# A change to a kernel

A Trainium2 kernel in Tile for eight cores. Each change is traced through the code before it is run; then its result is given, and at the end why.

## The inputs

From the reference program:

~~~python
kernel_name = 'mk_cond_resid_d2_seqx_r4_c0d4d3'
_drawn_inputs = setup_float32
def setup_float32(seed: int=0):
    np.random.seed(seed)
    _w = jnp.asarray
    def _rec_inputs():
        import jax
        import jax.numpy as jnp
        _rk = jax.random.key(0)
        x = -0.0003929 + 0.9999 * jax.random.normal(jax.random.fold_in(_rk, 1), (64, 64, 256), jnp.float32)
        _lenS = 64 - jax.random.randint(jax.random.fold_in(_rk, 7), (64,), 0, max(1, 64 // 4) + 1, jnp.int32)
        _lenS2 = 64 - jax.random.randint(jax.random.fold_in(_rk, 8), (64,), 0, max(1, 64 // 4) + 1, jnp.int32)
        cond_1024 = 0.00782532 + 1.00527 * jax.random.normal(jax.random.fold_in(_rk, 11), (64, 256), jnp.float32)
        return (x, cond_1024)
    x, cond_1024 = _rec_inputs()
    def _L0_cond_setup():
        import jax, jax.numpy as jnp
        import numpy as np
        EPS = 1e-08
        key = jax.random.key(0)
        ks = jax.random.split(key, 8)
        B, S, D, H = (8, 512, 256, 256)
        scale = 1.0 / np.sqrt(D)
        return {'input_seq': jax.random.normal(ks[0], (B, S, D), dtype=jnp.float32), 'initial_hidden': jax.random.normal(ks[1], (B, H), dtype=jnp.float32), 'W_f': jax.random.normal(ks[2], (H, D), dtype=jnp.float32) * scale, 'b_f': jnp.zeros((H,), dtype=jnp.float32), 'W_i': jax.random.normal(ks[3], (H, D), dtype=jnp.float32) * scale, 'b_i': jnp.zeros((H,), dtype=jnp.float32), 'W_h': jax.random.normal(ks[4], (H, D), dtype=jnp.float32) * scale, 'b_h': jnp.zeros((H,), dtype=jnp.float32)}
    _L0_cond_all = _L0_cond_setup()
    _L0_cond_in = {k: v for k, v in _L0_cond_all.items() if k in ('W_f', 'b_f', 'W_i', 'b_i', 'W_h', 'b_h')}
    del _L0_cond_all
    def _L1_cond_setup():
        import jax, jax.numpy as jnp
        import numpy as np
        N, T, D, H = (128, 128, 256, 256)
        key = jax.random.key(0)
        k1, k2, k3, k4 = jax.random.split(key, 4)
        x = jax.random.normal(k1, (N, T, D), dtype=jnp.float32)
        h0 = jax.random.normal(k2, (N, H), dtype=jnp.float32)
        Wx = jax.random.normal(k3, (D, H), dtype=jnp.float32) / np.sqrt(D)
        Wh = jax.random.normal(k4, (H, H), dtype=jnp.float32) / np.sqrt(H)
        b = jnp.zeros((H,), dtype=jnp.float32)
        return {'x': x, 'h0': h0, 'Wx': Wx, 'Wh': Wh, 'b': b}
    _L1_cond_all = _L1_cond_setup()
    _L1_cond_in = {k: v for k, v in _L1_cond_all.items() if k in ('Wx', 'Wh', 'b')}
    del _L1_cond_all
    return {'x': x, 'cond_1024': cond_1024, 'L0_cond_W_f': _L0_cond_in['W_f'], 'L0_cond_b_f': _L0_cond_in['b_f'], 'L0_cond_W_i': _L0_cond_in['W_i'], 'L0_cond_b_i': _L0_cond_in['b_i'], 'L0_cond_W_h': _L0_cond_in['W_h'], 'L0_cond_b_h': _L0_cond_in['b_h'], 'L1_cond_Wx': _L1_cond_in['Wx'], 'L1_cond_Wh': _L1_cond_in['Wh'], 'L1_cond_b': _L1_cond_in['b']}
def setup_float32(seed=0):
    import zlib
    import numpy as np
    out = dict(_drawn_inputs(seed))
    spreads = {'L0_cond_b_f': (0.0, 0.8),
     'L0_cond_b_i': (0.0, 0.8),
     'L0_cond_b_h': (0.0, 0.8),
     'L1_cond_b': (0.0, 0.1)}
    factors = {}
    for name, (base, spread) in spreads.items():
        noise = np.random.default_rng([zlib.crc32(name.encode()), seed]).standard_normal(out[name].shape)
        drawn = base * np.exp(spread * noise) if base else spread * noise
        out[name] = jnp.asarray(drawn.astype(out[name].dtype))
    for name, factor in factors.items():
        out[name] = (out[name] * factor).astype(out[name].dtype)
    return out
def setup_inputs():
    return {k: jnp.asarray(v).astype(jnp.bfloat16) for k, v in setup_float32(0).items()}
~~~

## The kernel

This version passes the check below.

~~~python
import concourse.bass as bass
import concourse.tile as tile
from concourse import mybir
BF = mybir.dt.bfloat16
F32 = mybir.dt.float32
AF = mybir.ActivationFunctionType
OP = mybir.AluOpType
ET = mybir.EngineType
EPS = 1e-8
SC = 2.0 ** 104
B = 8
CHUNKS = [(0, 4), (4, 8), (8, 16), (16, 32), (32, 48), (48, 64)]
OUTS = [(0, 16), (16, 32), (32, 48), (48, 56), (56, 61), (61, 64)]
EARLY = 8
def input_shard_spec():
    c = ("core_a", "core_b", "hbm")
    return {"x": (c, None, None), "cond_1024": (c, None)}
def flat(t):
    return t.rearrange("p a b -> p (a b)")
def kernel(tc, ins, outs):
    nc = tc.nc
    out = outs[0]
    x, cond = ins["x"], ins["cond_1024"]
    groups = [list(range(8))]
    with (
        tc.sbuf_pool(name="sb", bufs=1) as sb,
        tc.psum_pool(name="pxp", bufs=2) as pxp,
        tc.psum_pool(name="pw", bufs=2) as pw,
        tc.psum_pool(name="pc", bufs=1) as pc,
        tc.manual_schedule(engines={ET.PE, ET.Activation, ET.DVE, ET.Pool, ET.SP}),
    ):
        T = lambda shape, dt, name: sb.tile(shape, dt, name=name)
        V, A, G, P = nc.vector, nc.scalar, nc.gpsimd, nc.tensor
        def psx(shape, dt, name, tag):
            return pxp.tile(shape, dt, name=name, tag=tag)
        def mm(o, l, r, start, stop):
            P.matmul(o, l, r, start=start, stop=stop, skip_group_check=True)
        x_n = T([128, 4, 256], BF, "x_n")
        w_n = {g: T([128, 2, 256], BF, "wn_" + g) for g in "fih"}
        wx, wh = T([128, 2, 256], BF, "wx"), T([128, 2, 256], BF, "wh")
        cnd = T([8, 256], BF, "cnd")
        bA, bB = T([128, 128], BF, "bA"), T([128, 128], BF, "bB")
        ident, warm = T([128, 128], BF, "ident"), T([128, 128], BF, "warm")
        tiny = T([128, 1], F32, "tiny")
        def ldw(eng, dst, name):
            eng.dma_start(out=dst[:], in_=ins[name][:, :].rearrange("(c p) d -> p c d", p=128))
        def ldb(eng, dst, row, name):
            eng.dma_start(out=dst[row:row + 2, :], in_=ins[name][:].rearrange("(c p) -> c p", p=128))
        V.memset(warm[:], 0.0)
        V.memset(ident[:], 1.0)
        V.memset(bA[:], 0.0)
        V.memset(tiny[:], 0.0)
        V.memset(bB[:], 0.0)
        G.affine_select(out=ident[:], in_=ident[:], compare_op=OP.is_equal, fill=0.0, base=0,
                        pattern=[[-1, 128]], channel_multiplier=1)
        ldb(G, bA, 0, "L0_cond_b_f")
        ldb(G, bA, 2, "L0_cond_b_i")
        xr = x[:, :, :].rearrange("b (h q) d -> (b h) q d", q=4)
        nc.sync.dma_start(out=x_n[:, 0:2, :], in_=xr[:, 0:2, :])
        ldw(A, w_n["f"], "L0_cond_W_f")
        ldw(nc.sync, w_n["i"], "L0_cond_W_i")
        nc.sync.dma_start(out=x_n[:, 2:4, :], in_=xr[:, 2:4, :])
        ldw(nc.sync, w_n["h"], "L0_cond_W_h")
        ldw(nc.sync, wx, "L1_cond_Wx")
        ldw(nc.sync, wh, "L1_cond_Wh")
        G.dma_start(out=cnd[:], in_=cond[:, :])
        ldb(G, bB, 0, "L0_cond_b_h")
        ldb(G, bB, 2, "L1_cond_b")
        A.activation(tiny[:], tiny[:], AF.Sigmoid)
        gpad, dg, pg = (T([128, 145], F32, n) for n in ("gpad", "dg", "pg"))
        V.memset(gpad[:], 0.0)
        V.memset(dg[:], 0.0)
        V.memset(dg[:, 9::9], 1.0)
        pads = {}
        for w in sorted({t1 - t0 + 1 for t0, t1 in CHUNKS}):
            eng = V if w < 17 else G
            pads[w] = d = {"dr": T([128, 16 * w + 1], F32, f"dr{w}"), "mk": T([128, 16, w], F32, f"mk{w}"),
                           "df": T([128, 16, w], F32, f"df{w}"),
                           "wp": T([128, 16, w], F32, f"wp{w}")}
            eng.memset(d["dr"][:], 0.0)
            eng.memset(d["mk"][:], 1.0)
            eng.memset(d["mk"][:, :, 0], 0.0)
            eng.memset(d["df"][:], 0.0)
            eng.memset(d["wp"][:, :, 0], 0.0)
        x1 = T([128, 2, 78, 8], BF, "x1")
        H = T([128, 2, 78, 8], BF, "H")
        G.memset(x1[:, :, 64:78, :], 0.0)
        G.memset(H[:, :, 64:78, :], 0.0)
        wps = pw.tile([128, 128], F32, name="wps", tag="w")
        for i in range(23):
            mm(wps[:], warm[:], warm[:], True, True)
        xT = T([128, 4, 2, 128], BF, "xT")
        wT = {}
        def tx(q, eng):
            ps = psx([128, 2, 128], BF, "xT_ps", "xp1")
            for dc in range(2):
                P.transpose(ps[:, dc, :], x_n[:, q, dc * 128:(dc + 1) * 128], ident[:])
            if eng is A:
                A.copy(xT[:, q], ps[:])
            else:
                V.tensor_copy(xT[:, q], ps[:])
        def tw(g, eng):
            ps = psx([128, 2, 256], BF, "wT_ps", "xp0")
            for hc in range(2):
                for dc in range(2):
                    P.transpose(ps[:, dc, hc * 128:(hc + 1) * 128], w_n[g][:, hc, dc * 128:(dc + 1) * 128], ident[:])
            wT[g] = T([128, 2, 256], BF, "wT_" + g)
            if eng is A:
                A.copy(wT[g][:], ps[:])
            else:
                eng.tensor_copy(wT[g][:], ps[:])
        def rows(g, n, rep):
            return ident[:, g:g + n].unsqueeze(2).to_broadcast([128, n, rep])
        s_all, n_all = T([128, 4, 256], F32, "s_all"), T([128, 4, 256], F32, "n_all")
        sg = T([128, 4, 512], F32, "sg")
        m2, n2 = T([128, 2, 256], F32, "m2"), T([128, 2, 256], F32, "n2")
        m4, n4 = T([128, 16, 16], F32, "m4"), T([128, 16, 16], F32, "n4")
        m8, n8 = T([128, 16, 8], F32, "m8"), T([128, 16, 8], F32, "n8")
        def gates(q):
            gps = pw.tile([128, 4, 128], F32, name="gps", tag="w")
            mm(gps[:], bA[:], rows(0, 4, 128), True, False)
            for gi, g in enumerate("fi"):
                for hc in range(2):
                    for dc in range(2):
                        mm(gps[:, gi * 2 + hc, :], wT[g][:, dc, hc * 128:(hc + 1) * 128], xT[:, q, dc, :], False, dc == 1)
            A.activation(sg[:, q], flat(gps[:]), AF.Sigmoid)
        def fi(q):
            return sg[:, q, 0:256], sg[:, q, 256:512]
        def s_(q):
            fg, ig = fi(q)
            V.scalar_tensor_tensor(s_all[:, q], ig, EPS, fg, OP.add, OP.add)
        def n_(q, eng):
            if eng is G:
                G.tensor_scalar(n_all[:, q], s_all[:, q], EPS, None, OP.mult)
                G.tensor_tensor(n_all[:, q], n_all[:, q], fi(q)[0], OP.add)
            else:
                V.scalar_tensor_tensor(n_all[:, q], s_all[:, q], EPS, fi(q)[0], OP.mult, OP.add)
        def mul(eng, o, a, b):
            eng.tensor_tensor(o, a, b, OP.mult)
        def up(d4, d8):
            V.tensor_copy(d8[:, :, 0:1], d4[:, :, 1:2])
            V.scalar_tensor_tensor(d8[:, :, 1:8], d4[:, :, 2::2], SC, d4[:, :, 3::2], OP.mult, OP.mult)
        def spin(n):
            for _ in range(n):
                mm(wps[:], warm[:], warm[:], True, True)
        tx(0, A)
        tx(1, A)
        tw("f", V)
        spin(2)
        tw("i", V)
        tx(2, V)
        tx(3, V)
        h0_ps = psx([128, 2, 8], BF, "h0_ps", "xp1")
        spin(2)
        gates(0)
        tw("h", A)
        gates(1)
        gates(2)
        gates(3)
        for c in range(2):
            P.transpose(h0_ps[:, c, :], cnd[:, c * 128:(c + 1) * 128], ident[0:8, 0:8])
        h0 = T([128, 2, 8], BF, "h0")
        s_(0)
        n_(0, V)
        s_(1)
        n_(1, G)
        mul(V, m2[:, 0], s_all[:, 0], s_all[:, 1])
        mul(G, n2[:, 0], n_all[:, 0], n_all[:, 1])
        s_(2)
        V.tensor_copy(h0[:], h0_ps[:])
        n_(2, V)
        s_(3)
        mul(V, m2[:, 1], s_all[:, 2], s_all[:, 3])
        n_(3, V)
        mul(V, flat(m4[:]), m2[:, 0], m2[:, 1])
        mul(G, n2[:, 1], n_all[:, 2], n_all[:, 3])
        mul(G, flat(n4[:]), n2[:, 0], n2[:, 1])
        cps = pc.tile([128, 4, 2, 128], F32, name="cps")
        for qq in (0, 2):
            mm(cps[:, qq:qq + 2].rearrange("p q c t -> p c q t"), bB[:], ident[:, 0:2].unsqueeze(2).unsqueeze(3).to_broadcast([128, 2, 2, 128]), True, False)
            for hc in range(2):
                for dc in range(2):
                    mm(cps[:, qq:qq + 2, hc, :], wT["h"][:, dc, hc * 128:(hc + 1) * 128], xT[:, qq:qq + 2, dc, :], False, dc == 1)
        lr = T([128, 64, EARLY], F32, "lr")
        A.activation(lr[:], s_all[:].rearrange("p q (s h) -> p (q s) h", h=16)[:, :, 0:EARLY], AF.Ln)
        rr = T([128, 64, EARLY], F32, "rr")
        for a, b in ((0, 1), (1, EARLY)):
            A.activation(rr[:, :, a:b], lr[:, :, a:b], AF.Exp, scale=-1.0)
        def tv(t, h0_, h1_):
            return t.rearrange("p q (s h) -> p s h q", h=16)[:, :, h0_:h1_, :]
        xTs = xT[:].rearrange("p q c t -> p q (c t)")
        cpv = cps[:].rearrange("p q c t -> p q (c t)")
        x1v = x1[:].rearrange("p c t b -> p c b t")
        pgv = pg[:, 1:145].rearrange("p (s e) -> p s e", e=9)
        PGI = {4: 0, 8: 1, 16: 2, 24: 3, 32: 4, 40: 5, 48: 6, 56: 7, 64: 8}
        st = {"c": flat(h0[:]), "s": None}
        CH = [{} for _ in CHUNKS]
        def q4(t):
            return t.rearrange("p s (h q) -> p s h q", q=4)
        def recip(i):
            t0, t1 = CHUNKS[i]
            a, b = t0 // 4, t1 // 4
            if b > EARLY:
                r = T([128, 16, t1 - t0], F32, f"r{i}")
                V.reciprocal(q4(r[:]), tv(s_all[:], a, b))
                CH[i]["r"] = q4(r[:])
            else:
                CH[i]["r"] = rr[:].rearrange("p (q s) h -> p s h q", q=4)[:, :, a:b, :]
        def afv(i):
            t0, t1 = CHUNKS[i]
            n, a, b = t1 - t0, t0 // 4, t1 // 4
            w = n + 1
            d = CH[i]
            d["af"] = T([128, 16 * w + 1], F32, f"af{i}")
            d["v"] = T([128, 16, n], F32, f"v{i}")
            G.memset(d["af"][:, 0::w], 0.0)
            af4 = d["af"][:, 0:16 * w].rearrange("p (s w) -> p s w", w=w)[:, :, 1:]
            G.tensor_tensor(q4(af4), tv(n_all[:], a, b), d["r"], OP.mult)
            G.tensor_tensor(q4(d["v"][:]), tv(sg[:, :, 256:512], a, b), d["r"], OP.mult)
        def head(i):
            t0, t1 = CHUNKS[i]
            n, a, b = t1 - t0, t0 // 4, t1 // 4
            w = n + 1
            d = CH[i]
            c = pads[w]
            af, v = d["af"], d["v"]
            if i:
                V.tensor_copy(c["df"][:, :, 0], st["c"])
            V.tensor_copy(c["dr"][:, w::w], pgv[:, :, PGI[t1]])
            if i:
                V.tensor_copy(c["wp"][:, :, 0], st["s"])
            pk = T([128, 16 * w + 1], F32, f"pk{i}")
            V.tensor_tensor_scan(pk[:, 16 * w:0:-1], af[:, 16 * w:0:-1], c["dr"][:, 16 * w:0:-1], 0.0, OP.mult, OP.add)
            V.tensor_tensor(q4(v[:]), q4(v[:]), tv(cpv, a, b), OP.mult)
            ch = T([128, 16, w], F32, f"ch{i}")
            V.tensor_tensor_scan(flat(ch[:]), af[:, 0:16 * w], flat(c["df"][:]), 0.0, OP.mult, OP.add)
            st["c"] = ch[:, :, n]
            pk3 = pk[:, 0:16 * w].rearrange("p (s w) -> p s w", w=w)
            V.tensor_tensor(c["wp"][:, :, 1:], v[:], pk3[:, :, 1:], OP.mult)
            xc = T([128, 16, n], F32, f"xc{i}")
            V.tensor_tensor(q4(xc[:]), q4(ch[:, :, 1:]), tv(xTs, a, b), OP.add)
            cw = T([128, 16, w], F32, f"cw{i}")
            V.tensor_tensor_scan(flat(cw[:]), flat(c["mk"][:]), flat(c["wp"][:]), 0.0, OP.mult, OP.add)
            return n, t0, t1, cw, xc
        def tail(i, hd):
            n, t0, t1, cw, xc = hd
            hs = cw[:, :, 1:]
            st["s"] = hs[:, :, n - 1]
            V.tensor_tensor(x1v[:, :, :, t0:t1], hs.rearrange("p (c b) t -> p c b t", b=8), xc[:].rearrange("p (c b) t -> p c b t", b=8), OP.add)
        up(m4, m8)
        recip(0)
        afv(0)
        V.reciprocal(m8[:], m8[:])
        up(n4, n8)
        V.tensor_tensor(gpad[:, 0:144].rearrange("p (s e) -> p s e", e=9)[:, :, 1:], n8[:], m8[:], OP.mult)
        V.tensor_copy(pads[CHUNKS[0][1] + 1]["df"][:, :, 0], st["c"])
        V.tensor_tensor_scan(pg[:, 144:0:-1], gpad[:, 144:0:-1], dg[:, 144:0:-1], 0.0, OP.mult, OP.add)
        tail(0, head(0))
        for i in (1, 2, 3):
            recip(i)
            afv(i)
        xps = {}
        def xp_bias(i, j):
            t0, t1 = CHUNKS[i]
            xps[i, j] = psx([128, t1 - t0, 8], F32, f"xp{j}", f"xp{j}")
            mm(flat(xps[i, j][:]), bB[:], ident[:, 2 + j:3 + j].to_broadcast([128, (t1 - t0) * 8]), True, False)
        def xp_mm(i, j, k):
            t0, t1 = CHUNKS[i]
            mm(flat(xps[i, j][:]), wx[:, k, j * 128:(j + 1) * 128], flat(x1[:, k, t0:t1, :]), False, False)
        prev = [h0[:, 0, :], h0[:, 1, :]]
        fill = {}
        def at(t, f, *a):
            fill.setdefault(t, []).append(lambda: f(*a))
        for i, (t0, t1) in enumerate(CHUNKS[1:], 1):
            at(t0 - 3, xp_bias, i, 0)
            at(t0 - 3, xp_bias, i, 1)
            for k in range(2):
                at(t0 - 2, xp_mm, i, 0, k)
                at(t0 - 1, xp_mm, i, 1, k)
        for j in range(2):
            xp_bias(0, j)
        for j in range(2):
            for k in range(2):
                xp_mm(0, j, k)
        evs = [T([64, u1 - u0, 256], BF, f"ev{i}") for i, (u0, u1) in enumerate(OUTS)]
        cctx = tc.collective(replica_groups=groups, shared_outs=[e[:] for e in evs], sems=len(OUTS))
        ops = {}
        def out_mm(i, c, part):
            u0, u1 = OUTS[i]
            if i not in ops:
                ops[i] = pw.tile([128, 256], F32, name="op", tag="w")
            src = (x1, H)[part]
            e = u1 if u1 < 64 else u0 + 16
            mm(ops[i][0:(e - u0) * 8, c * 128:(c + 1) * 128], flat(src[:, c, u0:e, :]), ident[:], part == 0 and c == 0, part == 1)
        def send(i):
            u0, u1 = OUTS[i]
            m = (u1 - u0) * 8
            mine = T([m, 256], BF, f"mine{i}")
            V.tensor_copy(mine[:], ops[i][0:m, :])
            inc = cc.remote_dma_broadcast_einops(evs[i][:], mine[:], remote_sem=cc.sems[i], repeat="R (t b) f -> S (R b) t f", sizes={"b": 8})
            cc.wait_inc(cc.sems[i], inc, acquire=[evs[i][:]])
            nc.sync.dma_start(out=out[:, u0:u1, :], in_=evs[i][:])
        for i, (u0, u1) in enumerate(OUTS):
            a = min(u1, 62)
            at(a - 1, out_mm, i, 0, 0)
            at(a - 1, out_mm, i, 1, 0)
            at(u1, out_mm, i, 0, 1)
            at(u1, out_mm, i, 1, 1)
            at(u1, send, i)
        cc = None
        for i, (t0, t1) in enumerate(CHUNKS):
            if i + 1 < len(CHUNKS):
                if i + 1 > 3:
                    recip(i + 1)
                    afv(i + 1)
                tail(i + 1, head(i + 1))
            if i == 2:
                cc = cctx.__enter__()
            for t in range(t0, t1):
                for j, k in ((0, 0), (0, 1), (1, 0), (1, 1)):
                    mm(xps[i, j][:, t - t0, :], wh[:, k, j * 128:(j + 1) * 128], prev[k], False, t == t1 - 1 and k == 1)
                for j in range(2):
                    A.activation(H[:, j, t, :], xps[i, j][:, t - t0, :], AF.Tanh)
                prev = [H[:, 0, t, :], H[:, 1, t, :]]
                for f in fill.get(t, ()):
                    f()
        for f in fill[64]:
            f()
        cctx.__exit__(None, None, None)
~~~

## The check

Each version is built for the chip and then run in the instruction-level simulator with its race detector on. The run must end, and the outputs must be finite and agree with the reference within bounds. A version can fail by a data race, a semaphore race, a deadlock, NaN or inf, wrong values, a read of memory that it has not written, or a refusal by the build. The simulator fills memory that was never written with NaN and refuses most reads of bytes that still belong to an earlier tile. Tile gives a tile its slot at its first write; tiles of one tag take their slots in the order in which the code first writes them, while other ready work may be reordered; a deadlock over slots is found when the kernel is built.

## Change 1, to the kernel above

~~~diff
--- before.py
+++ after.py
@@ -86,18 +86,20 @@
         H = T([128, 2, 78, 8], BF, "H")
         G.memset(x1[:, :, 64:78, :], 0.0)
         G.memset(H[:, :, 64:78, :], 0.0)
-        wps = pw.tile([128, 128], F32, name="wps", tag="w")
+        wps = psx([128, 128], F32, "wps", "xp0")
         for i in range(23):
             mm(wps[:], warm[:], warm[:], True, True)
         xT = T([128, 4, 2, 128], BF, "xT")
         wT = {}
+        xps_ = {}
         def tx(q, eng):
             ps = psx([128, 2, 128], BF, "xT_ps", "xp1")
             for dc in range(2):
                 P.transpose(ps[:, dc, :], x_n[:, q, dc * 128:(dc + 1) * 128], ident[:])
+            xps_[q] = ps
             if eng is A:
                 A.copy(xT[:, q], ps[:])
-            else:
+            elif eng is V:
                 V.tensor_copy(xT[:, q], ps[:])
         def tw(g, eng):
             ps = psx([128, 2, 256], BF, "wT_ps", "xp0")
@@ -116,14 +118,19 @@
         m2, n2 = T([128, 2, 256], F32, "m2"), T([128, 2, 256], F32, "n2")
         m4, n4 = T([128, 16, 16], F32, "m4"), T([128, 16, 16], F32, "n4")
         m8, n8 = T([128, 16, 8], F32, "m8"), T([128, 16, 8], F32, "n8")
+        gp = {}
+        def g_bias(q):
+            gp[q] = pw.tile([128, 4, 128], F32, name="gps", tag="w")
+            mm(gp[q][:], bA[:], rows(0, 4, 128), True, False)
+        def g_mm(q, gi):
+            for hc in range(2):
+                for dc in range(2):
+                    mm(gp[q][:, gi * 2 + hc, :], wT["fi"[gi]][:, dc, hc * 128:(hc + 1) * 128], xT[:, q, dc, :], False, dc == 1)
         def gates(q):
-            gps = pw.tile([128, 4, 128], F32, name="gps", tag="w")
-            mm(gps[:], bA[:], rows(0, 4, 128), True, False)
-            for gi, g in enumerate("fi"):
-                for hc in range(2):
-                    for dc in range(2):
-                        mm(gps[:, gi * 2 + hc, :], wT[g][:, dc, hc * 128:(hc + 1) * 128], xT[:, q, dc, :], False, dc == 1)
-            A.activation(sg[:, q], flat(gps[:]), AF.Sigmoid)
+            g_bias(q)
+            g_mm(q, 0)
+            g_mm(q, 1)
+            A.activation(sg[:, q], flat(gp[q][:]), AF.Sigmoid)
         def fi(q):
             return sg[:, q, 0:256], sg[:, q, 256:512]
         def s_(q):
@@ -140,36 +147,35 @@
         def up(d4, d8):
             V.tensor_copy(d8[:, :, 0:1], d4[:, :, 1:2])
             V.scalar_tensor_tensor(d8[:, :, 1:8], d4[:, :, 2::2], SC, d4[:, :, 3::2], OP.mult, OP.mult)
-        def spin(n):
-            for _ in range(n):
-                mm(wps[:], warm[:], warm[:], True, True)
         tx(0, A)
         tx(1, A)
         tw("f", V)
-        spin(2)
         tw("i", V)
+        g_bias(0)
+        g_mm(0, 0)
+        g_mm(0, 1)
+        A.activation(sg[:, 0], flat(gp[0][:]), AF.Sigmoid)
         tx(2, V)
-        tx(3, V)
+        gates(1)
+        tx(3, None)
+        tw("h", A)
+        gates(2)
         h0_ps = psx([128, 2, 8], BF, "h0_ps", "xp1")
-        spin(2)
-        gates(0)
-        tw("h", A)
-        gates(1)
-        gates(2)
-        gates(3)
         for c in range(2):
             P.transpose(h0_ps[:, c, :], cnd[:, c * 128:(c + 1) * 128], ident[0:8, 0:8])
+        gates(3)
         h0 = T([128, 2, 8], BF, "h0")
         s_(0)
+        V.tensor_copy(xT[:, 3], xps_[3][:])
         n_(0, V)
         s_(1)
+        V.tensor_copy(h0[:], h0_ps[:])
         n_(1, G)
-        mul(V, m2[:, 0], s_all[:, 0], s_all[:, 1])
         mul(G, n2[:, 0], n_all[:, 0], n_all[:, 1])
         s_(2)
-        V.tensor_copy(h0[:], h0_ps[:])
+        mul(V, m2[:, 0], s_all[:, 0], s_all[:, 1])
+        s_(3)
         n_(2, V)
-        s_(3)
         mul(V, m2[:, 1], s_all[:, 2], s_all[:, 3])
         n_(3, V)
         mul(V, flat(m4[:]), m2[:, 0], m2[:, 1])
@@ -230,14 +236,14 @@
             if i:
                 V.tensor_copy(c["wp"][:, :, 0], st["s"])
             pk = T([128, 16 * w + 1], F32, f"pk{i}")
+            ch = T([128, 16, w], F32, f"ch{i}")
+            pk3 = pk[:, 0:16 * w].rearrange("p (s w) -> p s w", w=w)
+            xc = T([128, 16, n], F32, f"xc{i}")
+            V.tensor_tensor_scan(flat(ch[:]), af[:, 0:16 * w], flat(c["df"][:]), 0.0, OP.mult, OP.add)
             V.tensor_tensor_scan(pk[:, 16 * w:0:-1], af[:, 16 * w:0:-1], c["dr"][:, 16 * w:0:-1], 0.0, OP.mult, OP.add)
             V.tensor_tensor(q4(v[:]), q4(v[:]), tv(cpv, a, b), OP.mult)
-            ch = T([128, 16, w], F32, f"ch{i}")
-            V.tensor_tensor_scan(flat(ch[:]), af[:, 0:16 * w], flat(c["df"][:]), 0.0, OP.mult, OP.add)
             st["c"] = ch[:, :, n]
-            pk3 = pk[:, 0:16 * w].rearrange("p (s w) -> p s w", w=w)
             V.tensor_tensor(c["wp"][:, :, 1:], v[:], pk3[:, :, 1:], OP.mult)
-            xc = T([128, 16, n], F32, f"xc{i}")
             V.tensor_tensor(q4(xc[:]), q4(ch[:, :, 1:]), tv(xTs, a, b), OP.add)
             cw = T([128, 16, w], F32, f"cw{i}")
             V.tensor_tensor_scan(flat(cw[:]), flat(c["mk"][:]), flat(c["wp"][:]), 0.0, OP.mult, OP.add)
~~~

### Trace

1. The diff, in order.
- `wps` leaves pool `pw` tag "w" for `pxp` tag "xp0".
- `xps_` is a new dict; `tx` stores its PSUM tile in `xps_[q]`, and copies to `xT[:, q]` only when `eng` is A or V.
- `gates` is split into `g_bias` and `g_mm`, with tiles held in `gp`; tag "w" is unchanged.
- `spin` and its two calls go.
- The prologue is reordered: gate 0 is written inline after `tw("i", V)`, then `tx(2, V)`, `gates(1)`, `tx(3, None)`, `tw("h", A)`, `gates(2)`, the `h0_ps` transposes, `gates(3)`.
- `V.tensor_copy(xT[:, 3], xps_[3][:])` is new, after `s_(0)`.
- The copy into `h0`, `mul` into `m2[:, 0]` and `s_(3)` move.
- In `head`, the `ch` scan moves ahead of the `pk` scan, and some tile names move up.

2. PSUM space. `pxp` has tags xp0 and xp1 with 2 bufs each, so 4 banks; `pw` has tag "w" with 2 bufs, so 2 banks; `cps` is 4*2*128*4 = 4096 bytes, so 2 banks. The sum is 8 of 8. `wps` takes 512 bytes of one bank, under an existing tag, so the total does not move.

3. Does `wps` in xp0 block that tag? First writes in xp0 go wps (slot 0), wT_ps for f (slot 1), wT_ps for i (slot 0), wT_ps for h (slot 1), then `xps[0, 0]`. With `spin` gone, the last access of `wps` is the 23rd warm-up matmul, which stands before any `tw`. So slot 0 is released by work earlier on PE. The h tile needs `V.tensor_copy(wT["f"])`, which depends only on f's transposes. Each of those predecessors stands ahead of its user, so xp0 advances.

4. Tag xp1: tx 0 (slot 0), tx 1 (slot 1), tx 2 (slot 0), tx 3 (slot 1), h0_ps (slot 0), `xps[0, 1]` (slot 1).
- tx 2 needs the ScalarE copy of tx 0; tx 3 needs that of tx 1.
- h0_ps needs `V.tensor_copy(xT[:, 2], ...)`, which `tx(2, V)` issues.
- `xps[0, 1]` needs the reader of `xps_[3]`, which is the new V copy, long before it.
No slot waits on something behind its own user.

5. Tag "w" through the gates: gp[0] slot 0, gp[1] slot 1, gp[2] slot 0 after sigmoid 0, gp[3] slot 1 after sigmoid 1. ScalarE order is copy 0, copy 1, sigmoid 0, sigmoid 1, `wT["h"]` copy, sigmoid 2, sigmoid 3. The `wT["h"]` copy needs the transposes of h, which precede `gates(2)` on PE. No circular wait arises. Each group starts with a `True` bias matmul over the whole 2048-byte bank and adds with start `False`; the Trainium skill's PSUM page says the first matmul of a group clears the bits and later ones accumulate. That sequence is unaltered by the split.

6. Who writes `xT[:, q]` before `g_mm(q, ...)` reads it? The read is `xT[:, q, dc, :]` as moving operand.
- q = 0: `tx(0, A)` takes the A branch, `A.copy(xT[:, 0], ...)`, before the inline gate 0. Written.
- q = 1: `tx(1, A)`, likewise before `gates(1)`.
- q = 2: `tx(2, V)` takes `elif eng is V`, before `gates(2)`.
- q = 3: `tx(3, None)` takes neither branch. It transposes into PSUM and stores `xps_[3]`, and `xT[:, 3]` is not written there.

7. Where then is `xT[:, 3]` first written, and does `gates(3)` come before or after? The lines run: `gates(2)`, `h0_ps = psx(...)`, the two `P.transpose(h0_ps...)`, `gates(3)`, `h0 = T(...)`, `s_(0)`, `V.tensor_copy(xT[:, 3], xps_[3][:])`. So `gates(3)` is traced two statements ahead of the only write. Its `g_mm(3, 0)` and `g_mm(3, 1)` issue 8 matmuls on `xT[:, 3, 0, :]` and `xT[:, 3, 1, :]`.

8. Can Tile mend that order? Dependencies come from the access history as instructions are traced. When the matmuls of `gates(3)` are recorded, the history of those bytes holds no write, so they get no wait on VectorE. The later copy is recorded as a write after those reads, so it waits for them. The order is therefore forced the wrong way: read first, copy second, on every schedule. No race is left, because the write is ordered behind the read, and no cycle either: the copy waits for `gates(3)`, which waits for sigmoid 1 and the slots of step 5, none of which needs the copy.

9. What do those bytes hold? `T` allocates `xT` in `sb` with bufs=1 under its own name, and no memset touches it. Row q = 3 is 2*128*2 = 512 bytes per partition, outside the ranges written for q = 0, 1, 2. It is memory never written, which the simulator fills with NaN. The contraction spans all 128 partitions, so every element of the f and i columns of `gp[3]` would be spoiled, and `sg[:, 3]` and `s_all[:, 3]` after it. The first event is the read itself in the first matmul of `g_mm(3, 0)`.

10. The remaining places.
- `s_(3)` before `n_(2, V)`: `s_` reads only `sg[:, 3]`, so the order is free.
- `mul(V, m2[:, 0], ...)` after `s_(2)` still follows `s_(0)` and `s_(1)`; its first reader, `m4`, is later.
- The `h0` copy follows its two transposes, and `prev` and `st` read it later.
- In `head`, the `ch` scan reads `af` and `c["df"]`, both written above it (`df` column 0 by the copy when i > 0, by the copy before `head(0)` otherwise). `pk3` is only a view, read after the `pk` scan. These hold.
- The `cps` matmuls read `xT[:, 2:4]` after the copy, so they would see good data.

11. Weighing: one fault, certain on every schedule. `gates(3)` consumes `xT[:, 3]` before its sole writer is even traced. Slots, banks and waits elsewhere hold. The forecast is a failure by a read of never-written SBUF; NaN in `sg` would be its consequence if the read itself were let through.

Verdict before the run: it reads memory that it has not written, or goes out of bounds (chance of passing: 3 in 100).

### Result

The version read memory that it had not written, or went out of bounds.

~~~text
concourse.bass_interp.WorkerFailure: Worker process crashed during simulation: 1 (exit code 1), 2 (exit code 1), 3 (exit code 1), 4 (exit code 1), 5 (exit code 1), 6 (exit code 1), 7 (exit code 1), 8 (exit code 1)
Worker 1 raised RuntimeError: Attempt to read data for sbuf tensor xT_200 (id: 35) accessed memory that's uninitialized
(The other workers' errors are in this exception's `raised`, and on stderr.)
~~~

## Trying a fix

Step 7 found this fault, and step 9 names the read that the message reports: `xT_200` is tile `xT`, row 3, read by `g_mm(3, 0)`. A repair must put the copy ahead of that read; moving `gates(3)` below it leaves each engine's own order unchanged.

~~~diff
--- before.py
+++ after.py
@@ -164,8 +164,8 @@
         for c in range(2):
             P.transpose(h0_ps[:, c, :], cnd[:, c * 128:(c + 1) * 128], ident[0:8, 0:8])
-        gates(3)
         h0 = T([128, 2, 8], BF, "h0")
         s_(0)
         V.tensor_copy(xT[:, 3], xps_[3][:])
+        gates(3)
         n_(0, V)
         s_(1)
~~~

The matmuls of `g_mm(3, 0)` and `g_mm(3, 1)` now follow the only write of `xT[:, 3]` and wait for it. The new wait cannot close a cycle: the copy needs the transposes of `tx(3, None)` and, on VectorE, `s_(0)`, which needs only sigmoid 0. `xps_[3]` holds slot 1 of xp1 while `h0_ps` takes slot 0, and PSUM stays at 8 banks. A second fault hidden by the crash is the remaining risk, and a small one. Chance of passing: 94 in 100.

The patched version passed the check.

The run confirms that the order of `gates(3)` and the copy was the fault; the patched version was not run on a chip. The message names tensor `xT_200`, but neither its row nor its reader; both follow from the code. The patch cures the fault and keeps the change, yet on VectorE the copy stays behind `s_(0)`, so the eight matmuls of `g_mm(3, 0)` and `g_mm(3, 1)` wait for that too; the bias matmul of `gates(3)` does not read `xT` and does not wait for the copy. The copy alone could go above `gates(3)` instead (not run).

## Why change 1 failed

Dependencies follow the access history in program order: a read recorded before the only write of its bytes gets no wait for it, and the write is ordered behind the read. In change 1 the matmuls of `g_mm(3, 0)` and `g_mm(3, 1)` are such reads of `xT[:, 3]`. Before the change, `tx(3, V)` made the copy inside the helper, ahead of `gates(3)`. A chip would be harmed: the matmuls would take whatever SBUF held as x for q = 3, so `sg[:, 3]` would be wrong (not run).

The trace in hindsight. The forecast was right. Steps 6 to 9 decided it. The result confirms an uninitialized read of `xT`, not NaN downstream. Step 7 is false in "two statements ahead of the only write": between `gates(3)` and the copy stand `h0 = T(...)` and `s_(0)`, so the copy is the third statement after it. The order itself is right. The other counts, 8 banks and 8 matmuls and 512 bytes, hold. The banks and slots of steps 2 to 5 got through the build, where a deadlock over slots is found, since the crash came during simulation. The places of step 10 are not shown by the failing run; the patched version passed with the same slots, `head` order and order on each engine. No step rested on left-out lines.

To carry over. When a change takes a tile's copy out of a helper and issues it later by hand, find the first reader of that slice and check that the new write stands ahead of it in program order.
